# A change to a kernel

A Trainium2 kernel in Tile for eight cores. Each change is traced through the code before it is run; then its result is given, and at the end why.

## The inputs

From the reference program:

~~~python
kernel_name = 'mk_perceiver_d1_seqx_r4_b1bd10'
~~~

The reference program's inputs, by name, type and shape, before any split over the cores:

~~~text
x: bfloat16 [32, 64, 256]
ctx_1024: bfloat16 [32, 1601, 256]
L0_xattn_ws_w: bfloat16 [256, 4096]
L0_xattn_sa_wq: bfloat16 [256, 256]
L0_xattn_sa_wk: bfloat16 [256, 256]
L0_xattn_sa_wv: bfloat16 [256, 256]
L0_xattn_qa_q: bfloat16 [64, 256]
L0_xattn_qa_wk: bfloat16 [256, 256]
L0_xattn_qa_wv: bfloat16 [256, 256]
L0_xattn_mn_w: bfloat16 [64, 256]
L0_xattn_hn_w: bfloat16 [64, 256]
L0_attn_Wq: bfloat16 [256, 256]
L0_attn_bq: bfloat16 [256]
L0_attn_Wk1: bfloat16 [256, 256]
L0_attn_bk1: bfloat16 [256]
L0_attn_Wk2: bfloat16 [256, 256]
L0_attn_bk2: bfloat16 [256]
L0_attn_Wv1: bfloat16 [256, 256]
L0_attn_bv1: bfloat16 [256]
L0_attn_Wv2: bfloat16 [256, 256]
L0_attn_bv2: bfloat16 [256]
L0_attn_g1: bfloat16 [16]
L0_attn_g2: bfloat16 [16]
L0_attn_g3: bfloat16 [16]
L0_attn_g4: bfloat16 [16]
L0_attn_ln_g: bfloat16 [256]
L0_attn_ln_b: bfloat16 [256]
L0_attn_Wo: bfloat16 [256, 256]
L0_attn_bo: bfloat16 [256]
L0_ffn_router_weight: bfloat16 [8, 256]
L0_ffn_router_bias: bfloat16 [8]
L0_ffn_gate_up_proj: bfloat16 [8, 1024, 256]
L0_ffn_gate_up_proj_bias: bfloat16 [8, 1024]
L0_ffn_down_proj: bfloat16 [8, 256, 512]
L0_ffn_down_proj_bias: bfloat16 [8, 256]
~~~

## The kernel

This version passes the check below. Parts that the changes do not touch are left out, as marked.

~~~python
import math
from contextlib import ExitStack
import concourse.bass as bass
import concourse.tile as tile
from concourse import mybir
BF = mybir.dt.bfloat16
F32 = mybir.dt.float32
AF = mybir.ActivationFunctionType
OP = mybir.AluOpType
AX = mybir.AxisListType
ALL8 = ("core_a", "core_b", "hbm")
GROUPS = [list(range(8))]
PRE = "L0_attn_"
def input_shard_spec():
    spec = {
        "x": (ALL8, None, None),
        "ctx_1024": (ALL8, None, None),
        "L0_xattn_ws_w": (None, ALL8),
        "L0_ffn_gate_up_proj": (ALL8, None, None),
        "L0_ffn_down_proj": (ALL8, None, None),
    }
    for w in ("Wq", "Wk1", "Wv1", "Wk2", "Wv2", "Wo"):
        spec[PRE + w] = (ALL8, None)
    return spec
class Pinned:
    def __init__(self, tc, eng):
        self.tc, self.eng, self.on = tc, eng, True
    def __getattr__(self, name):
        f = getattr(self.eng, name)
        def call(*a, **k):
            r = f(*a, **k)
            return self.tc.keep_in_program_order(r) if self.on and hasattr(r, "ins") else r
        return call
class Lane:
    def __init__(self, tc, eng):
        self.tc, self.eng, self.prev = tc, eng, None
    def __getattr__(self, name):
        f = getattr(self.eng, name)
        def call(*a, **k):
            r = f(*a, **k)
            if hasattr(r, "ins"):
                if self.prev is not None:
                    dep = mybir.DependencyInfo(mybir.DependencyClass.NoSync, mybir.DependencyReason.DATA)
                    self.tc.add_manual_dep(r.ins, self.prev.name, dep, reason="lane")
                self.prev = r.ins
            return r
        return call
class Op:
    def __init__(self, eng, cost, reads=(), w=None, al=None, fr=None, serial=True, favor=0.0, slack=0.0):
        self.eng, self.cost, self.reads, self.w = eng, cost, reads, w
        self.al, self.fr, self.serial = al, fr, serial
        self.slot = None
        self.favor, self.slack = favor, slack
class Sched:
    HOP = 0.16
    SAME = {"P": 0.0, "V": 0.12, "A": 0.12, "G": 0.1, "-": 0.0}
    def __init__(self, now, rings):
        self.free = dict.fromkeys("PVAG", now)
        self.done = {}
        self.now = now
        self.ring = rings
        self.ref = []
    def at(self, label, t):
        self.done[label] = (t, "-")
    def when(self, st, op):
        best = None
        for e, c in zip(op.eng, op.cost if isinstance(op.cost, tuple) else (op.cost,) * len(op.eng)):
# ... lines 68 to 89 left out
        for st in live:
# ... lines 91 to 105 left out
    def drive(self, *streams):
        live = []
        for g, pen in streams:
            kind = pen if isinstance(pen, str) else ""
            st = {"g": g, "pen": 0.0 if kind else pen, "last": None, "op": None, "n": 0, "lead": kind == "lead", "follow": kind == "follow"}
            st["op"] = next(g, None)
            if st["op"] is not None:
                live.append(st)
        while live:
            pick = None
            for st in live:
                b = self.when(st, st["op"])
                if b is None:
                    continue
                key = b[0] + st["pen"]
                if st["pen"] > 0.0 and b[2] != "-":
                    key += self.hold(live, b)
                if pick is None or key < pick[0]:
                    pick = (key, st, b)
            assert pick is not None, [(s["op"].eng, s["op"].reads, s["op"].al) for s in live]
            _, st, (t, c, e) = pick
            op = st["op"]
            end = t + c
            if e != "-":
                self.free[e] = end
            st["last"] = (end, e)
            st["n"] += 1
            if st["lead"]:
                self.ref.append((e, c))
            if op.w is not None:
                self.done[op.w] = (end, e)
            if op.al:
                op.slot = (op.al, self.ring[op.al][0])
                self.ring[op.al][0] += 1
            op.eng = e
            if op.fr:
                self.ring[op.fr[0]][1][op.fr[1]] = end
            try:
                st["op"] = st["g"].send(op)
            except StopIteration:
                live.remove(st)
def kernel(tc, ins, outs):
    nc = tc.nc
    out = outs[0]
    G, SP = nc.gpsimd, nc.sync
    PE, V, A = Pinned(tc, nc.tensor), Pinned(tc, nc.vector), Pinned(tc, nc.scalar)
    GP = Pinned(tc, nc.gpsimd)
    LP, LV, LA = Lane(tc, nc.tensor), Lane(tc, nc.vector), Lane(tc, nc.scalar)
    NE = 3072
    O_DN = 2048
    NW = 1024
    NA = 384
    CH = ((0, 104), (104, 97))
    with (
        tc.tile_pool(name="const", bufs=1) as cp,
        tc.tile_pool(name="work", bufs=2) as wp,
        tc.tile_pool(name="ps", bufs=2, space=bass.MemoryType.PSUM) as pm,
        tc.tile_pool(name="chain", bufs=2, space=bass.MemoryType.PSUM) as pc,
        tc.tile_pool(name="pacc", bufs=2, space=bass.MemoryType.PSUM) as pa,
        tc.tile_pool(name="tp", bufs=2, space=bass.MemoryType.PSUM) as pt_,
    ):
        def T(shape, dt, name):
            return cp.tile(shape, dt, name=name)
        ph1 = ExitStack()
        p1 = ph1.enter_context(tc.tile_pool(name="ph1", bufs=1))
        early = ExitStack()
        ep = early.enter_context(tc.tile_pool(name="early", bufs=1))
        def T1(shape, dt, name):
            return p1.tile(shape, dt, name=name)
        def TE(shape, dt, name):
            return ep.tile(shape, dt, name=name)
        def mmps(name):
            return pm.tile([128, 512], F32, name=name, tag="mm")
        def chps(t, name):
            return pc.tile([128, 512], F32, name=name, tag="ch") if t else pt_.tile([128, 512], F32, name=name, tag="tp")
        def chtp(t, name):
            return pc.tile([128, 1024], BF, name=name, tag="ch") if t else pt_.tile([128, 1024], BF, name=name, tag="tp")
        def accps(name):
            return pa.tile([128, 512], F32, name=name, tag="acc")
        def tpps(name):
            return pt_.tile([128, 1024], BF, name=name, tag="tp")
        A.preload_act_table_set("exp_and_others")
        wz = cp.tile([128, 512], BF, name="wz")
        V.memset(wz[:], 0.0)
        wps = [None]
        def warm(n):
            if wps[0] is None:
                wps[0] = accps("warm")
            for _ in range(n):
                PE.matmul(wps[0][:], wz[:, 0:128], wz[:], start=True, stop=True)
# ... lines 196 to 203 left out
        def ld_ctx(eng, b):
            eng.dma_start(ctxn0[:, b, :], ctx[b, 0:832, :].rearrange("(n r) d -> n (r d)", r=8))
            eng.dma_start(ctxn1[0:96, b, :], ctx[b, 832:1600, :].rearrange("(n r) d -> n (r d)", r=8))
# ... lines 207 to 213 left out
        NB = 1024 + 256 + 8
        brow = T([128, NB], BF, "brow")
# ... lines 216 to 227 left out
        GP.affine_select(out=ident[:], in_=ident[:], compare_op=OP.is_equal, fill=0.0, base=0, pattern=[[-1, 128]], channel_multiplier=1)
# ... lines 229 to 251 left out
        CT = T1([128, 16, 4, 202], BF, "CT")
        e0 = T([128, 128], BF, "e0")
        bones = T([128, 128], F32, "bones")
        Pp = [T([128, 202], BF, "Pp%d" % t) for t in range(2)]
        mhalf = T([128, 1], F32, "mhalf")
# ... lines 257 to 261 left out
        def early_consts():
            V.memset(CT[:, 2:16, :, 200:201], 0.0)
            V.memset(bones[:], 0.0)
            for h in range(2):
                V.memset(bones[64 * h:64 * h + 64, 64 * h:64 * h + 64], 1.0 / 64)
            for t in range(2):
                V.memset(Pp[t][:], 0.0)
            V.memset(mhalf[:], -0.5)
        evn = [0]
        def evac(dst, src):
            evn[0] += 1
            if evn[0] % 2:
                V.tensor_copy(dst, src)
            else:
                A.copy(dst, src)
# ... lines 277 to 291 left out
        es = T1([128, NE], BF, "es")
        gall = T1([128, 8, 256], BF, "gall")
        w2all = T1([128, 8, NW], BF, "w2all")
        wat = T([128, 8, NA], BF, "wat")
        wall = T([128, 8, NE], BF, "wall")
        bc = ExitStack()
        cc = bc.enter_context(tc.collective(replica_groups=GROUPS, shared_outs=[gall[:], w2all[:], wat[:], wall[:]], sems=4))
        def bcast(i, dst, src):
            inc = cc.remote_dma_broadcast_einops(dst[:], src, remote_sem=cc.sems[i], repeat="R p f -> S p R f")
            if True:
                tc.keep_in_program_order(cc.last_trigger)
            return lambda: cc.wait_inc(cc.sems[i], inc, acquire=[dst[:]])
        warm(2)
        p = mmps("p_g")
# ... lines 306 to 314 left out
        GP.affine_select(out=E16[:], in_=E16[:], compare_op=OP.is_ge, fill=0.0, base=0, pattern=[[1, 256]], channel_multiplier=-16)
        GP.affine_select(out=E16[:], in_=E16[:], compare_op=OP.is_ge, fill=0.0, base=15, pattern=[[-1, 256]], channel_multiplier=16)
# ... lines 317 to 330 left out
        def prep_wa():
            p = tpps("p_wa")
            pv = p[:, 0:384].rearrange("p (c w i) -> p c w i", c=2, w=6)
            for ch in range(2):
                PE.transpose(p[:, 192 * ch:192 * ch + 128], wa[:, 128 * ch:128 * ch + 128], ident[:])
                PE.transpose(p[:, 192 * ch + 128:192 * ch + 192], wb[:, 128 * ch:128 * ch + 128], ident[0:64, 0:64])
            esw = was[:].rearrange("p (c w i) -> p c w i", c=2, w=6)
            V.tensor_tensor(out=esw[:, :, 0:5, :], in0=pv[:, :, 0:5, :], in1=idl[:].unsqueeze(2).to_broadcast([128, 2, 5, 32]), op=OP.add)
            V.tensor_copy(esw[:, :, 5, :], pv[:, :, 5, :])
            return bcast(2, wat, was[:])
        waits = []
        def prep_expert():
# ... lines 343 to 353 left out
            evac(es[:, O_DN:O_DN + 1024], p[:])
            waits.append(bcast(3, wall, es[:]))
        def ctx_T(b, ks=(4, 8, 12, 0)):
            for k0 in ks:
# ... lines 358 to 360 left out
                for kk in range(4):
                    k = k0 + kk
                    L = 97 if k < 2 else 96
# ... lines 364 to 370 left out
        def w2tile(k, ab):
            return 4 * ab + k // 4, k % 4
        PT = [T([104, 2, 2, 2, 64], BF, "PT%d" % t) for t in range(2)]
        def scores(t, sc, ks=range(16)):
            for k in ks:
                for ab in range(2):
                    R, ft = w2tile(k, ab)
                    for j in range(2):
                        PE.matmul(sc[64 * j:64 * j + 64, 0:200], gall[:, R, ft * 64:ft * 64 + 64],
                                  CT[:, k, 2 * t + j, ab:ab + 200], start=(k == START[t] and ab == 0), stop=(k == STOP[t] and ab == 1))
        START, STOP = (4, 4), (3, 3)
        def softmax(t, sc):
            mx = wp.tile([128, 1], F32, name="mx")
            V.tensor_reduce(out=mx[:], in_=sc[:, 0:200], axis=AX.X, op=OP.max)
            nb = wp.tile([128, 1], F32, name="nb")
            V.tensor_scalar(out=nb[:], in0=mx[:], scalar1=-1.0 / 16, scalar2=None, op0=OP.mult)
            pe = wp.tile([128, 200], F32, name="pe", bufs=1)
            sm = wp.tile([128, 1], F32, name="sm")
            yield
            A.activation(pe[:], sc[:, 0:200], AF.Exp, bias=nb[:], scale=1.0 / 16, accum_out=sm[:])
            yield
            V.reciprocal(sm[:], sm[:])
            V.tensor_scalar(out=Pp[t][:, 1:201], in0=pe[:], scalar1=sm[:], scalar2=None, op0=OP.mult)
        def probs_T(t):
            p = tpps("p_pt")
            for c, (m0, L) in enumerate(CH):
                for ab in range(2):
                    PE.transpose(p[0:L, (2 * c + ab) * 128:(2 * c + ab + 1) * 128], Pp[t][:, m0 + 1 - ab:m0 + 1 - ab + L], ident[:])
            for c, (m0, L) in enumerate(CH):
                for j in range(2):
                    V.tensor_copy(PT[t][0:L, c, j, :, :], p[0:L, 256 * c:256 * c + 256].rearrange("p (a j q) -> p j a q", a=2, j=2)[:, j])
        xln = T([128, 2, 256], F32, "xln")
        def rsig(dst, src, eps):
            l = wp.tile([128, 1], F32, name="lnt", bufs=6)
            V.tensor_scalar(out=l[:], in0=src, scalar1=eps, scalar2=None, op0=OP.add)
            G.tensor_tensor(out=dst, in0=l[:], in1=mhalf[:], op=OP.pow)
        def lnorm(dst, src):
            st = wp.tile([128, 6], F32, name="st", bufs=4)
            V.bn_stats(out=st[:], in_=src)
            mv = wp.tile([128, 2], F32, name="mv", bufs=4)
            V.bn_aggr(out=mv[:], in_=st[:])
            rs = wp.tile([128, 1], F32, name="rs", bufs=4)
            rsig(rs[:], mv[:, 1:2], 1e-05)
            V.tensor_scalar(out=dst, in0=src, scalar1=mv[:, 0:1], scalar2=rs[:], op0=OP.subtract, op1=OP.mult)
        x1 = T([128, 2, 256], F32, "x1")
        VA = {"V": V, "A": A}
        def cpy(e):
            return V.tensor_copy if e == "V" else A.copy
        mem, memi, PWT, pws = {}, {}, {}, {}
        def mem_pe(t):
            for g in range(10):
                if g < 8:
                    o_ = yield Op("P", 0.268, reads=(("PT", t), ("ev", t, g - 4)) if g >= 4 else (("PT", t),), al="mm", serial=False)
                    if g == 0:
                        pwp[0] = pwp[0] or ph1.enter_context(tc.tile_pool(name="pwp", bufs=8, reuse_waits="tile"))
                    p = mmps("pw")
                    pws[t, g] = (p, o_.slot)
                    for kk in range(2):
                        if kk:
                            yield Op("P", 0.268, w=("pw", t, g))
                        k = 2 * g + kk
                        for j in range(2):
                            b = 2 * t + j
                            for c, (m0, L) in enumerate(CH):
                                if c == 1 and k >= 2:
                                    L = 96
                                src = ctxn0 if c == 0 else ctxn1
                                o = (2 * kk + j) * 128
                                PE.matmul(p[:, o:o + 128], src[0:L, b, 128 * k:128 * k + 128],
                                          PT[t][0:L, c, j, :, :].rearrange("p a q -> p (a q)"), start=(c == 0), stop=(c == 1))
                if g >= 2:
                    o_ = yield Op("P", 0.268, reads=(("ev", t, g - 2), "w2"), al="acc" if g == 2 else None, serial=False)
                    if g == 2:
                        if "w2" not in waited:
                            waited.add("w2")
                            wait_w2()
                        mem[t] = accps("mem")
                        memi[t] = o_.slot
                    for k in (2 * g - 4, 2 * g - 3):
                        if k % 2:
                            yield Op("P", 0.268, w=("mem", t) if g == 9 else ("fold", t, g - 2))
                        for ab in range(2):
                            R, ft = w2tile(k, ab)
                            PE.matmul(mem[t][:, 0:256], PWT[t, g - 2][:, k % 2, ab].rearrange("p j q -> p (j q)"),
                                      w2all[:, R, ft * 256:ft * 256 + 256], start=(k == 0 and ab == 0), stop=(k == 15 and ab == 1))
        def mem_ev(t):
            for g in range(8):
                prev = [("fold", 0, g) if g < 7 else ("mem", 0)] if t else []
                o_ = yield Op("A" if t else "VA", 0.54 if t else (0.68, 0.54), reads=[("pw", t, g)] + prev, w=("ev", t, g), fr=None, serial=False)
                p, slot = pws[t, g]
                PWT[t, g] = pwp[0].tile([128, 2, 2, 2, 64], BF, name="PWT")
                pv = p[:].rearrange("p (k j a q) -> p k a j q", k=2, j=2, a=2)
                for kk in range(2):
                    cpy(o_.eng)(PWT[t, g][:, kk], pv[:, kk])
                S.ring["mm"][1][slot[1]] = S.free[o_.eng]
        pwp = [None]
        waited = set()
        def ln(key, dst, src, fr=None):
            yield Op("V", 0.34)
            st = wp.tile([128, 6], F32, name="st" + key, bufs=1)
            V.bn_stats(out=st[:], in_=src)
            yield Op("V", 0.07)
            mv = wp.tile([128, 2], F32, name="mv" + key, bufs=1)
            V.bn_aggr(out=mv[:], in_=st[:])
            rs = yield from rsq(key, mv[:, 1:2], 1e-05)
            yield Op("V", 0.32, fr=fr)
            V.tensor_scalar(out=dst, in0=src, scalar1=mv[:, 0:1], scalar2=rs[:], op0=OP.subtract, op1=OP.mult)
        def rsq(key, src, eps):
            yield Op("V", 0.07)
            l = wp.tile([128, 1], F32, name="lnt" + key, bufs=1)
            V.tensor_scalar(out=l[:], in0=src, scalar1=eps, scalar2=None, op0=OP.add)
            yield Op("G", 0.51)
            r = wp.tile([128, 1], F32, name="rs" + key, bufs=1)
            GP.tensor_tensor(out=r[:], in0=l[:], in1=mhalf[:], op=OP.pow)
            return r
        def x_ln():
            yield Op("-", 0.0, reads=("xt",))
            for t in range(2):
                yield from ln("x", xln[:, t, :], xt[:, t, :])
                yield Op("A", 0.36)
                junk = wp.tile([128, 256], BF, name="junk%d" % t, bufs=1)
                A.activation(junk[:], xln[:, t, :], AF.Square, scale=1.0 / 16, accum_out=sq[:, t, 3:4])
                yield Op("V", 0.07, w=("xln", t))
                V.tensor_scalar(out=sq[:, t, 3:4], in0=sq[:, t, 3:4], scalar1=1.1920929e-07, scalar2=None, op0=OP.add)
                yield Op("G", 0.62, w=("u1", t), serial=False, reads=(("xln", t),))
                GP.tensor_tensor(out=u1[:, t, :], in0=xln[:, t, :], in1=hnw[:], op=OP.mult)
        sq = T([128, 2, 4], F32, "sq")
        sqs = T([128, 2, 4], F32, "sqs")
        u1 = T([128, 2, 256], F32, "u1")
        def post_mem(t):
            key = str(t)
            yield Op("-", 0.0, reads=(("mem", t), ("xln", t)), w=("pm", t))
            m = mem[t]
            yield Op("A", 0.36, w=("sq0", t))
            junk = wp.tile([128, 256], BF, name="junk" + key, bufs=1)
            A.activation(junk[:], m[:, 0:256], AF.Square, scale=1.0 / 16, accum_out=sq[:, t, 0:1])
            yield Op("V", 0.34, reads=(("pm", t),), w=("a", t), serial=False)
            a = wp.tile([128, 256], F32, name="h" + key, bufs=1)
            V.tensor_tensor(out=a[:], in0=m[:, 0:256], in1=mnw[:], op=OP.mult)
            av[t] = a
            yield Op("P", 0.1, reads=(("sq0", t),), w=("ms", t), serial=False)
            PE.matmul(m[:, 256:257], bones[:], sq[:, t, 0:1], start=True, stop=True)
            yield Op("V", 0.4, reads=(("a", t),), w=("sq1", t), serial=False)
            junv = wp.tile([128, 256], BF, name="xn" + key, bufs=1)
            V.scalar_tensor_tensor(out=junv[:], in0=a[:], scalar=2.0 / 256, in1=xln[:, t, :], op0=OP.mult, op1=OP.mult, accum_out=sq[:, t, 1:2])
            yield Op("-", 0.0, reads=(("ms", t),), serial=False)
            r = yield from rsq(key, m[:, 256:257], 1.1920929e-07)
            yield Op("-", 0.0, w=("r", t))
            yield Op("P", 0.1, reads=(("sq1", t), ("sq2", t)), w=("s3", t), serial=False)
            PE.matmul(m[:, 257:260], bones[:], sq[:, t, 1:4], start=True, stop=True)
            yield Op("V", 0.07, reads=(("s3", t),), w=("s3c", t), fr=memi[t], serial=False)
            V.tensor_copy(sqs[:, t, 1:4], m[:, 257:260])
            yield Op("V", 0.07, reads=(("s3c", t), ("r", t)), serial=False)
            t1 = wp.tile([128, 1], F32, name="ss" + key, bufs=2)
            V.tensor_scalar(out=t1[:], in0=sqs[:, t, 2:3], scalar1=r[:], scalar2=sqs[:, t, 1:2], op0=OP.mult, op1=OP.add)
            yield Op("V", 0.07, w=("h2", t))
            h2 = wp.tile([128, 1], F32, name="ss" + key, bufs=2)
            V.tensor_scalar(out=h2[:], in0=t1[:], scalar1=r[:], scalar2=sqs[:, t, 3:4], op0=OP.mult, op1=OP.add)
            yield Op("G", 0.51, w=("hr", t))
            hr = wp.tile([128, 1], F32, name="hr" + key, bufs=1)
            GP.tensor_tensor(out=hr[:], in0=h2[:], in1=mhalf[:], op=OP.pow)
            yield Op("V", 0.4, reads=(("u2", t), ("u1", t), ("r", t)), w=("w", t), serial=False)
            V.scalar_tensor_tensor(out=a[:], in0=u2s[t][:], scalar=r[:], in1=u1[:, t, :], op0=OP.mult, op1=OP.add)
            yield Op("V", 0.4, reads=(("hr", t),))
            V.scalar_tensor_tensor(out=x1[:, t, :], in0=a[:], scalar=hr[:], in1=xt[:, t, :], op0=OP.mult, op1=OP.add)
        pcols = T([128, 70], F32, "pcols")
        bu1 = T([128, 32], F32, "bu1")
        bg1 = T([128, 32], F32, "bg1")
        gE = T([16, 2, 256], BF, "gE")
# ... lines 540 to 547 left out
        def consts_g2():
            GP.memset(e0[:], 0.0)
            GP.memset(e0[0:1, :], 1.0)
            GP.memset(bo1[:], 0.0)
            for h in range(2):
                GP.memset(bo1[64 * h:64 * h + 64, 64 * h:64 * h + 64], 1.0)
        def consts_v():
            V.memset(o16[:], 1.0 / 64)
            V.tensor_copy(gcf[:], gcol[:])
            for i in range(2):
                V.tensor_scalar(out=gE[:, i, :], in0=E16[:], scalar1=gcf[:, 2 * i:2 * i + 1], scalar2=None, op0=OP.mult)
# ... lines 559 to 573 left out
        def consts_e(p2, p3):
            V.tensor_scalar(out=bu1[:], in0=pcols[:, 0:64].rearrange("p (e u i) -> p e u i", e=8, u=2)[:, :, 1, :],
                            scalar1=1.0, scalar2=None, op0=OP.add)
            V.tensor_scalar(out=bg1[:], in0=pcols[:, 0:64].rearrange("p (e u i) -> p e u i", e=8, u=2)[:, :, 0, :],
                            scalar1=1.702, scalar2=None, op0=OP.mult)
            V.tensor_copy(g13[:], p2[:])
            V.tensor_copy(gp[:], p3[:, 0:8].rearrange("p (a b) -> p a b", a=2))
            for ch in range(2):
                V.tensor_scalar(out=bqg[:, ch:ch + 1], in0=pcols[:, 64 + ch:65 + ch], scalar1=gp[:, ch, 3:4], scalar2=gp[:, ch, 1:2], op0=OP.mult, op1=OP.add)
            for i in range(4):
                V.tensor_scalar(out=mask4[:, 128 * i:128 * i + 128], in0=p3[:, 128:256], scalar1=1.0 / 64, scalar2=None, op0=OP.mult)
        def W(w, ch):
            o = ch * 192 + w * 32
            return wat[:, :, o:o + 32]
        wqT = T([128, 2, 256], BF, "wqT")
        def mk_wq():
            yield Op("-", 0.0, reads=("wat",))
            for ch in range(2):
                yield Op("G", 0.6, w="wq")
                GP.tensor_copy(wqT[:, ch, :].rearrange("p (r i) -> p r i", r=8), W(0, ch))
        x2 = T([128, 2, 256], F32, "x2")
        hnT = T([128, 2, 256], BF, "hnT")
        acc = T([128, 2, 256], F32, "acc")
        cw = T([128, 2, 8], F32, "cw")
        def kv_bias(t, half):
            o_ = yield Op("P", 0.27, al=CH_T[t], serial=False)
            p = chps(t, "p_kv")
            PE.matmul(p[:], e0[:], brow[:, 512 * half:512 * half + 512], start=True, stop=False)
            return p, o_.slot
        def to_T(t, src, w=None):
            o_ = yield Op("P", 0.2, al=CH_T[t], w=w)
            p = chtp(t, "p_t")
            for ch in range(2):
                PE.transpose(p[:, 128 * ch:128 * ch + 128], src[:, 128 * ch:128 * ch + 128], ident[:])
            return p, o_.slot
        CH_T = ("tp", "ch")
        kvs, sms, p12s, qTs, qgs, uvs, xnTs, av, u2s = {}, {}, {}, {}, {}, {}, {}, {}, {}
        def q_side(t):
            key = str(t)
            o_ = yield Op("P", 0.3, al="ch", reads=(("xnT", t), "wq") + ((("ps", t, 1),) if t else ()), w=("pq", t))
            qTs[t] = wp.tile([128, 2, 128], BF, name="qT" + key, bufs=1)
            qgs[t] = wp.tile([128, 2, 128], BF, name="qg" + key, bufs=1)
# ... lines 616 to 625 left out
        def p12_side(t):
            for j in range(2):
                yield Op("G", 0.62, reads=(("sm", t, j),), w=("p12", t, j))
                p12s[t, j] = wp.tile([128, 256], BF, name="p12%d" % t, bufs=2)
                GP.tensor_tensor(out=p12s[t, j][:], in0=sms[t, j][:, 0:256], in1=sms[t, j][:, 256:512], op=OP.mult)
        def uv_side(t):
            o_ = yield Op("P", 0.3, al=CH_T[t], reads=(("ps", t, 1),))
            p = chps(t, "p_uv")
            for i in range(2):
                PE.matmul(p[:, 256 * i:256 * i + 256], bo1[:], kvs[t][:, 3 - 2 * i, :], start=True, stop=True)
            yield Op("V", 0.6, fr=o_.slot, w=("uv", t))
            uvs[t] = wp.tile([128, 512], BF, name="uvk%d" % t, bufs=1)
            V.tensor_tensor(out=uvs[t][:], in0=p[:], in1=g13[:], op=OP.mult)
        def pm_side(t):
            yield Op("A", 0.36, reads=(("a", t),), w=("sq2", t))
            junk = wp.tile([128, 256], BF, name="junk%d" % t, bufs=1)
            A.activation(junk[:], av[t][:], AF.Square, scale=1.0 / 16, accum_out=sq[:, t, 2:3])
        def u2_side(t):
            o_ = yield Op("VG", (0.34, 0.62), reads=(("sq1", t),), w=("u2", t))
            u2s[t] = wp.tile([128, 256], F32, name="hw%d" % t, bufs=1)
            (V if o_.eng == "V" else GP).tensor_tensor(out=u2s[t][:], in0=av[t][:], in1=hnw[:], op=OP.mult)
        def sides(t):
            return [(f(t), 0.0) for f in (q_side, pm_side, u2_side, p12_side, uv_side)]
        def attn(t):
            key = str(t)
            C = CH_T[t]
            def tl(shape, dt, name, bufs=1):
                return wp.tile(shape, dt, name=name + key, bufs=bufs)
            xn = tl([128, 256], BF, "xn")
            yield from ln(key, xn[:], x1[:, t, :])
            p, sl = yield from to_T(t, xn, ("pxn", t))
            xnT = tl([128, 2, 128], BF, "xnT")
            xnTs[t] = xnT
            ps = [(yield from kv_bias(t, 0))]
            o_ = yield Op("VA", (0.25, 0.28), favor=0.3 if t else 0.0, fr=sl, w=("xnT", t), reads=(("pxn", t),), serial=False)
            cpy(o_.eng)(xnT[:], p[:, 0:256].rearrange("p (a b) -> p a b", a=2))
            kv = tl([128, 4, 256], BF, "kv")
            for half in range(2):
                if half:
                    ps.append((yield from kv_bias(t, 1)))
                o_ = yield Op("P", 0.53, w=("pkv", t, half), reads=(("xnT", t), "wat"), serial=False)
                p, sl = ps[half]
                for ch in range(2):
                    o = ch * 192 + (1 + 2 * half) * 32
# ... lines 670 to 691 left out
            for ch in range(2):
                for j in range(2):
                    q = slice(64 * j, 64 * j + 64)
                    PE.matmul(p[q, :].rearrange("p (i c e) -> p i c e", i=2, c=2)[:, :, ch, :], qTs[t][:, ch, q],
                              sms[t, j][:].rearrange("p (i c e) -> p i c e", i=2, c=2)[:, :, ch, :], start=True, stop=True)
            for i in range(2):
                yield Op("V", 0.33, fr=o_.slot if i else None, reads=(("po", t), ("uv", t)), w=("y", t, i), serial=False)
                uv = uvs[t]
                V.tensor_tensor(out=uv[:, 256 * i:256 * i + 256], in0=p[:, 256 * i:256 * i + 256], in1=uv[:, 256 * i:256 * i + 256], op=OP.mult)
                if i == 0:
                    sao = (yield Op("P", 0.3, al=C, reads=(("qg", t), ("p12", t, 0), ("p12", t, 1)), w=("po4", t), serial=False)).slot
                    pao = chps(t, "p_o4")
                    PE.matmul(pao[:, 0:256], wz[:, 0:128], wz[:, 0:256], start=True, stop=False)
                    for ch in range(2):
                        c = slice(128 * ch, 128 * ch + 128)
                        for j in range(2):
                            q = slice(64 * j, 64 * j + 64)
                            PE.matmul(pao[q, c], qgs[t][:, ch, q], p12s[t, j][:, c], start=False, stop=False)
            for i in range(2):
                yield Op("P", 0.135, reads=(("y", t, i), ("po4", t)), serial=False, w=("ao", t))
                PE.matmul(pao[:, 0:256], ident[:], uv[:, 256 * i:256 * i + 256], start=False, stop=(i == 1))
            n = tl([128, 256], BF, "xn")
            yield from ln(key, n[:], pao[:, 0:256], fr=sao)
            p, sl = yield from to_T(t, n)
            nT = tl([128, 2, 128], BF, "xnT")
            o_ = yield Op("VA", (0.52, 0.56), fr=sl, favor=0.3 if t else 0.0)
            for ch in range(2):
                pt, sc_, bi = p[:, 128 * ch:128 * ch + 128], pcols[:, 66 + ch:67 + ch], pcols[:, 68 + ch:69 + ch]
                if o_.eng == "V":
                    V.tensor_scalar(out=nT[:, ch, :], in0=pt, scalar1=sc_, scalar2=bi, op0=OP.mult, op1=OP.add)
                else:
                    A.activation(nT[:, ch, :], pt, AF.Identity, bias=bi, scale=sc_)
            o_ = yield Op("P", 0.45, al=C)
            p = chps(t, "p_o2")
            PE.matmul(p[:, 0:256], e0[:], brow[:, 1024:1280], start=True, stop=False)
            for ch in range(2):
                PE.matmul(p[:, 0:256], nT[:, ch, :], W(5, ch), start=False, stop=(ch == 1))
            yield Op("V", 0.34, fr=o_.slot)
            V.tensor_tensor(out=x2[:, t, :], in0=p[:, 0:256], in1=x1[:, t, :], op=OP.add)
            hn = tl([128, 256], BF, "xn")
            yield from ln(key, hn[:], x2[:, t, :])
            p, sl = yield from to_T(t, hn)
            o_ = yield Op("VA", (0.25, 0.28), favor=0.3 if t else 0.0, fr=sl, w=("hnT", t))
            cpy(o_.eng)(hnT[:, :, 128 * t:128 * t + 128], p[:, 0:256].rearrange("p (a b) -> p a b", a=2))
        def router(t):
            key = str(t)
            def tl(shape, dt, name):
                return wp.tile(shape, dt, name=name + key, bufs=1)
            o_ = yield Op("P", 0.1, al=CH_T[t])
            p = chps(t, "p_r")
            PE.matmul(p[:, 0:8], e0[:], brow[:, 1280:1288], start=True, stop=False)
            for dh in range(2):
                PE.matmul(p[:, 0:8], hnT[:, dh, 128 * t:128 * t + 128], rwT[:, dh, :], start=False, stop=(dh == 1))
            lg, m8, nm, ex, th = (tl([128, n], F32, nme) for n, nme in ((8, "lg"), (8, "m8"), (1, "nm"), (8, "ex"), (8, "th")))
            yield Op("V", 0.07, fr=o_.slot)
# ... lines 747 to 770 left out
            p = pa.tile([128, 1024], BF, name="p_c", tag="acc")
# ... lines 772 to 781 left out
        SMAX = 1.702 * 7.0 / (1.0 + math.exp(-1.702 * 7.0))
        pg, pu, fs, fu, fh, pd = {}, {}, {}, {}, {}, {}
        LAG = 3
        def ffn_pe(t):
            for e in range(8 + LAG):
                if e < 8:
                    for g, dst, al in ((0, pg, "mm"), (1, pu, "tp")):
# ... lines 789 to 792 left out
                        if "wall" not in waited:
                            waited.add("wall")
                            open_ffn()
                        p = mmps("p_gt") if g == 0 else pt_.tile([128, 512], F32, name="p_up", tag="tp")
# ... lines 797 to 813 left out
        def back(t, e, n, name):
            i = 8 * t + e - n
            return [(name, i // 8, i % 8)] if i >= 0 else []
        def ffn_gate(t):
            for e in range(8):
                for it in range(4):
                    yield Op("A", 0.25, reads=[("pg", t, e)] + back(t, e, 4, "fh"), w=("fs", t, e) if it == 3 else None, serial=False)
                    if it == 0:
                        p, slot = pg[t, e]
                        s = fp[0].tile([128, 512], BF, name="fs")
                    f = slice(128 * it, 128 * it + 128)
                    A.activation(s[:, f], p[:, f], AF.Silu, bias=bg1[:, 4 * e + it:4 * e + it + 1], scale=1.702)
                S.ring["mm"][1][slot[1]] = S.free["A"]
                fs[t, e] = s
        def ffn_upb(t):
            for e in range(8):
# ... lines 830 to 832 left out
                u = fp[0].tile([128, 512], BF, name="fu")
# ... lines 834 to 842 left out
        def ffn_act(t):
            for e in range(8):
# ... lines 845 to 851 left out
                if True:
                    for f in (slice(0, 256), slice(256, 512)):
                        o_ = yield Op("VG", (0.2, 0.62), reads=[("fuc", t, e), ("fsc", t, e)] + back(t, e, 4, "pd"), w=("fh", t, e) if f.start else None, serial=False)
                        if f.start == 0:
                            h = fp[0].tile([128, 512], BF, name="fh")
                        (V if o_.eng == "V" else GP).tensor_tensor(out=h[:, f], in0=s[:, f], in1=u[:, f], op=OP.mult)
# ... lines 858 to 860 left out
        def ffn_acc(t):
            for e in range(8):
                yield Op("V", 0.4, reads=(("pd", t, e), ("acc", t, e - 1)), w=("acc", t, e), serial=False)
                p, slot = pd[t, e]
                dst = yo[:, 256 * t:256 * t + 256] if e == 7 else acc[:, t, :]
                V.scalar_tensor_tensor(out=dst, in0=p[:, 0:256], scalar=cw[:, t, e:e + 1], in1=acc[:, t, :], op0=OP.mult, op1=OP.add)
                S.ring["acc"][1][slot[1]] = S.free["V"]
        def run(*gens):
            for g in gens:
                for _ in g:
                    pass
        def T_ops(b):
            for k0 in (4, 8, 12, 0):
                o_ = yield Op("P", 0.42, reads=("ctx%d" % b,), al=CH_T[b // 3], w=("pct", b, k0), serial=False)
                sl = o_.slot
                p = chtp(b // 3, "p_ct")
                pv = p[:, 0:808].rearrange("p (k n) -> p k n", k=4)
                for kk in range(4):
                    k = k0 + kk
                    L = 97 if k < 2 else 96
                    PE.transpose(pv[:, kk, 0:104], ctxn0[:, b, 128 * k:128 * k + 128], ident[0:104, 0:104])
                    PE.transpose(pv[:, kk, 104:104 + L], ctxn1[0:L, b, 128 * k:128 * k + 128], ident[0:L, 0:L])
                o_ = yield Op("VA", (0.5, 0.76), favor=0.3 if b > 1 else 0.0, fr=sl, w=("CT", b, k0), serial=False, reads=(("pct", b, k0),))
                if k0 == 0:
                    cpy(o_.eng)(CT[:, 0:2, b, 0:201], pv[:, 0:2, 0:201])
                    cpy(o_.eng)(CT[:, 2:4, b, 0:200], pv[:, 2:4, 0:200])
                else:
                    cpy(o_.eng)(CT[:, k0:k0 + 4, b, 0:200], pv[:, :, 0:200])
        scs = {}
        def S1_ops():
            for k0 in (4, 8, 12, 0):
                for k in range(k0, k0 + 4):
                    o_ = yield Op("P", 0.22, reads=(("CT", 2, k0), ("CT", 3, k0)), al="acc" if k == 4 else None, w="sc1", serial=False)
                    if k == 4:
                        scs[1] = (accps("sc"), o_.slot)
                    scores(1, scs[1][0], (k,))
            yield from sm_ops(1)
        def sm_ops(t):
            sc, slot = scs[t]
            yield Op("V", 0.3)
            mx = wp.tile([128, 1], F32, name="mx", bufs=2)
            V.tensor_reduce(out=mx[:], in_=sc[:, 0:200], axis=AX.X, op=OP.max)
            yield Op("V", 0.07)
            nb = wp.tile([128, 1], F32, name="nb", bufs=2)
            V.tensor_scalar(out=nb[:], in0=mx[:], scalar1=-1.0 / 16, scalar2=None, op0=OP.mult)
            yield Op("A", 0.4, fr=slot)
            pe = wp.tile([128, 200], F32, name="pe", bufs=1)
            sm = wp.tile([128, 1], F32, name="sm", bufs=2)
# ... lines 909 to 922 left out
        def wa_ops():
            o_ = yield Op("P", 0.3, reads=("ctx3",), al="tp")
            p = tpps("p_wa")
            pv = p[:, 0:384].rearrange("p (c w i) -> p c w i", c=2, w=6)
            for ch in range(2):
                PE.transpose(p[:, 192 * ch:192 * ch + 128], wa[:, 128 * ch:128 * ch + 128], ident[:])
                PE.transpose(p[:, 192 * ch + 128:192 * ch + 192], wb[:, 128 * ch:128 * ch + 128], ident[0:64, 0:64])
            esw = was[:].rearrange("p (c w i) -> p c w i", c=2, w=6)
            yield Op("V", 0.35, fr=o_.slot)
            V.tensor_tensor(out=esw[:, :, 0:5, :], in0=pv[:, :, 0:5, :], in1=idl[:].unsqueeze(2).to_broadcast([128, 2, 5, 32]), op=OP.add)
            V.tensor_copy(esw[:, :, 5, :], pv[:, :, 5, :])
            yield Op("G", 1.0, w="wa_sent")
            bcast(2, wat, was[:])()
            yield Op("-", 5.0, w="wat")
        def expert_ops():
            for dh in range(2):
                o_ = yield Op("P", 0.55, reads=("gun",), al="ch", serial=False)
                sl = o_.slot
                p = chtp(1, "p_gu")
                for j in range(8):
                    PE.transpose(p[:, 128 * j:128 * j + 128], gun[:, j, 128 * dh:128 * dh + 128], ident[:])
                o_ = yield Op("VA", (0.62, 0.92), favor=0.8, fr=sl, w=("es", dh))
                cpy(o_.eng)(es[:, 1024 * dh:1024 * dh + 1024], p[:])
            o_ = yield Op("P", 0.55, reads=("dnn",), al="ch", serial=False)
            sl = o_.slot
            p = chtp(1, "p_dn")
            for it in range(4):
                for dt in range(2):
                    PE.transpose(p[:, it * 256 + dt * 128:it * 256 + dt * 128 + 128], dnn[:, dt, 128 * it:128 * it + 128], ident[:])
            o_ = yield Op("VA", (0.62, 0.92), favor=0.8, fr=sl, w=("es", 2))
            cpy(o_.eng)(es[:, O_DN:O_DN + 1024], p[:])
            yield Op("G", 1.0, reads=(("es", 0), ("es", 1), ("es", 2), "wa_sent"))
            waits.append(bcast(3, wall, es[:]))
            yield Op("-", 18.5, w="wall")
        GP.dma_start(gun[:], ins["L0_ffn_gate_up_proj"][0].rearrange("(a p) m -> p a m", p=128))
        GP.dma_start(dnn[:], ins["L0_ffn_down_proj"][0].rearrange("(a p) m -> p a m", p=128))
        consts_g2()
        early.close()
        S = Sched(15.8, {"tp": [0, {}], "mm": [0, {}], "ch": [0, {}], "acc": [1, {0: 0.0}]})
        for label, at in (("ctx0", 15.8), ("ctx1", 20.3), ("ctx2", 25.0), ("ctx3", 26.5), ("g", 19.7), ("w2", 32.6), ("gun", 33.0), ("dnn", 34.0),
                          ("E16", 19.1), ("prow", 16.0), ("xt", 21.3)):
            S.at(label, at)
        def warm_ops():
            while ("CT", 1, 0) not in S.done:
                yield Op("P", 0.27, slack=0.1)
                warm(1)
        def warm_mid():
            yield Op("-", 0.0, reads=(("mem", 1),))
            while ("hnT", 0) not in S.done and ("acc", 0, -1) not in S.done:
                yield Op("P", 0.14, slack=0.12)
                PE.matmul(mem[1][:, 256 + 32:512], wz[:, 0:128], wz[:, 0:224], start=True, stop=True)
        def S0_ops():
            yield Op("-", 0.0, reads=("g",))
            wait_g()
            for k in (tuple(range(4, 16)) + (0, 1, 2, 3)):
                o_ = yield Op("P", 0.22, reads=(("CT", 0, k // 4 * 4), ("CT", 1, k // 4 * 4)), al="acc" if k == 4 else None, serial=False)
                if k == 4:
                    scs[0] = (accps("sc"), o_.slot)
                scores(0, scs[0][0], (k,))
            yield from sm_ops(0)
        def const_ops():
            o_ = yield Op("P", 0.25, reads=("prow",), al="tp")
            p = tpps("p_pr")
            PE.transpose(p[:, 0:128], prow[:], ident[:])
            for dh in range(2):
                PE.transpose(p[:, 128 + 8 * dh:136 + 8 * dh], rwn[:, 128 * dh:128 * dh + 128], ident[0:8, 0:8])
            yield Op("V", 0.14)
            V.tensor_copy(pcols[:], p[:, 0:70])
            yield Op("V", 0.07, fr=o_.slot)
            V.tensor_copy(rwT[:], p[:, 128:144].rearrange("p (a b) -> p a b", a=2))
            yield Op("V", 0.65, reads=("E16",))
            consts_v()
            og = yield Op("P", 0.28, al="ch")
            p2 = chps(1, "p_og")
            for i in range(2):
                PE.matmul(p2[:, 256 * i:256 * i + 256], o16[:], gE[:, i, :], start=True, stop=True)
            yield Op("A", 0.55, fr=og.slot)
            A.copy(g13[:], p2[:])
            ogp = yield Op("P", 0.1, al="ch")
            p3 = chps(1, "p_gp")
            for ch in range(2):
                PE.matmul(p3[:, 4 * ch:4 * ch + 4], E16[:, 128 * ch:128 * ch + 128], gcol[:], start=True, stop=True)
            PE.matmul(p3[:, 128:256], E16[:, 0:128], E16[:, 0:128], start=True, stop=True)
            yield Op("V", 0.09)
            V.tensor_scalar(out=bu1[:], in0=pcols[:, 0:64].rearrange("p (e u i) -> p e u i", e=8, u=2)[:, :, 1, :],
                            scalar1=1.0, scalar2=None, op0=OP.add)
            yield Op("V", 0.09)
            V.tensor_scalar(out=bg1[:], in0=pcols[:, 0:64].rearrange("p (e u i) -> p e u i", e=8, u=2)[:, :, 0, :],
                            scalar1=1.702, scalar2=None, op0=OP.mult)
            yield Op("V", 0.07)
            V.tensor_copy(gp[:], p3[:, 0:8].rearrange("p (a b) -> p a b", a=2))
            for ch in range(2):
                yield Op("V", 0.19)
                V.tensor_scalar(out=bqg[:, ch:ch + 1], in0=pcols[:, 64 + ch:65 + ch], scalar1=gp[:, ch, 3:4], scalar2=gp[:, ch, 1:2], op0=OP.mult, op1=OP.add)
            for i in range(4):
                yield Op("V", 0.2, fr=ogp.slot if i == 3 else None, w="consts" if i == 3 else None)
                V.tensor_scalar(out=mask4[:, 128 * i:128 * i + 128], in0=p3[:, 128:256], scalar1=1.0 / 64, scalar2=None, op0=OP.mult)
        ph2 = ExitStack()
        fp, yall, coll = [None], [], [None]
        def open_ffn():
            ph1.close()
            fp[0] = ph2.enter_context(tc.tile_pool(name="ffn", bufs=4, reuse_waits="tile"))
            waits[0]()
            bc.close()
            yall.extend(fp[0].tile([128, 8, 256], BF, name="yall%d" % t, bufs=1) for t in range(2))
            coll[0] = ph2.enter_context(tc.collective(replica_groups=GROUPS, shared_outs=[y[:] for y in yall], sems=2))
        ov = out[:, :, :].rearrange("(r t b) n d -> (b n) r t d", r=8, t=2)
        def send(t):
            yield Op("G", 1.0, reads=(("acc", t, 7),))
            cc = coll[0]
            inc = cc.remote_dma_broadcast_einops(yall[t][:], yo[:, 256 * t:256 * t + 256], remote_sem=cc.sems[t], repeat="R p f -> S p R f")
            tc.keep_in_program_order(cc.last_trigger)
            cc.wait_inc(cc.sems[t], inc, acquire=[yall[t][:]])
            SP.dma_start(ov[:, :, t], yall[t][:])
        def chain(t):
            yield from post_mem(t)
            yield from attn(t)
            yield from router(t)
        ffn = lambda t: [(g(t), 0.05 + 0.05 * t) for g in (ffn_pe, ffn_gate, ffn_upb, ffn_act, ffn_acc)]
        S.drive((S0_ops(), -0.3), (chain(0), "lead"), (chain(1), "follow"), *sides(0), *sides(1),
                (T_ops(0), -0.2), (T_ops(1), -0.2), (const_ops(), -0.1), (wa_ops(), -0.5),
                (T_ops(2), -0.2), (T_ops(3), -0.2), (S1_ops(), -0.2), (expert_ops(), -0.15), (mem_ev(0), -0.1), (mem_pe(0), -0.1),
                (mem_ev(1), 0.0), (mem_pe(1), 0.0),
                (x_ln(), 0.3), (mk_wq(), 0.5), (warm_ops(), 0.15), (warm_mid(), 0.1),
                *ffn(0), *ffn(1), (send(0), 0.0), (send(1), 0.0))
        ph2.close()
~~~

## The check

Each version is built for the chip and then run in the instruction-level simulator with its race detector on. The run must end, and the outputs must be finite and agree with the reference within bounds. A version can fail by a data race, a semaphore race, a deadlock, NaN or inf, wrong values, a read of memory that it has not written, or a refusal by the build. The simulator fills memory that was never written with NaN and refuses most reads of bytes that still belong to an earlier tile. Tile gives a tile its slot at its first write; tiles of one tag take their slots in the order in which the code first writes them, while other ready work may be reordered; a deadlock over slots is found when the kernel is built. The race detector takes semaphore waits and drains, with what follows from them, as order. Queue order serves between TensorE's matmuls and transposes, except in the row-tile case below; on another engine it does not order a compute instruction's write after an earlier compute instruction's read, whatever the distance. It also counts as data races, when nothing orders them, two engines on one PSUM bank and 32-partition quadrant, reads included; two matmuls from different row tiles of one tiling mode into one bank and quadrant; and two Pool instructions in which different Q7 cores both read or both write the same 16 partitions, the cores being counted from each operand's start partition. A wait on an engine's compute instruction covers its earlier compute instructions. Most reads of SBUF or PSUM bytes last written under another tensor's name are refused, padding included.

## Change 1, to the kernel above

~~~diff
--- before.py
+++ after.py
@@ -476,20 +476,17 @@
             yield Op("V", 0.32, fr=fr)
             V.tensor_scalar(out=dst, in0=src, scalar1=mv[:, 0:1], scalar2=rs[:], op0=OP.subtract, op1=OP.mult)
         def rsq(key, src, eps):
-            yield Op("V", 0.07)
-            l = wp.tile([128, 1], F32, name="lnt" + key, bufs=1)
-            V.tensor_scalar(out=l[:], in0=src, scalar1=eps, scalar2=None, op0=OP.add)
             yield Op("G", 0.51)
             r = wp.tile([128, 1], F32, name="rs" + key, bufs=1)
-            GP.tensor_tensor(out=r[:], in0=l[:], in1=mhalf[:], op=OP.pow)
+            GP.tensor_scalar(out=r[:], in0=src, scalar1=eps, scalar2=-0.5, op0=OP.add, op1=OP.pow)
             return r
         def x_ln():
             yield Op("-", 0.0, reads=("xt",))
             for t in range(2):
                 yield from ln("x", xln[:, t, :], xt[:, t, :])
-                yield Op("A", 0.36)
-                junk = wp.tile([128, 256], BF, name="junk%d" % t, bufs=1)
-                A.activation(junk[:], xln[:, t, :], AF.Square, scale=1.0 / 16, accum_out=sq[:, t, 3:4])
+                yield Op("V", 0.4)
+                junk = wp.tile([128, 256], BF, name="xn%d" % t, bufs=1)
+                V.scalar_tensor_tensor(out=junk[:], in0=xln[:, t, :], scalar=1.0 / 256, in1=xln[:, t, :], op0=OP.mult, op1=OP.mult, accum_out=sq[:, t, 3:4])
                 yield Op("V", 0.07, w=("xln", t))
                 V.tensor_scalar(out=sq[:, t, 3:4], in0=sq[:, t, 3:4], scalar1=1.1920929e-07, scalar2=None, op0=OP.add)
                 yield Op("G", 0.62, w=("u1", t), serial=False, reads=(("xln", t),))
@@ -514,7 +511,10 @@
             junv = wp.tile([128, 256], BF, name="xn" + key, bufs=1)
             V.scalar_tensor_tensor(out=junv[:], in0=a[:], scalar=2.0 / 256, in1=xln[:, t, :], op0=OP.mult, op1=OP.mult, accum_out=sq[:, t, 1:2])
             yield Op("-", 0.0, reads=(("ms", t),), serial=False)
-            r = yield from rsq(key, m[:, 256:257], 1.1920929e-07)
+            yield Op("V", 0.07)
+            ms = wp.tile([128, 1], F32, name="lnt" + key, bufs=1)
+            V.tensor_copy(ms[:], m[:, 256:257])
+            r = yield from rsq(key, ms[:], 1.1920929e-07)
             yield Op("-", 0.0, w=("r", t))
             yield Op("P", 0.1, reads=(("sq1", t), ("sq2", t)), w=("s3", t), serial=False)
             PE.matmul(m[:, 257:260], bones[:], sq[:, t, 1:4], start=True, stop=True)
@@ -533,6 +533,7 @@
             V.scalar_tensor_tensor(out=a[:], in0=u2s[t][:], scalar=r[:], in1=u1[:, t, :], op0=OP.mult, op1=OP.add)
             yield Op("V", 0.4, reads=(("hr", t),))
             V.scalar_tensor_tensor(out=x1[:, t, :], in0=a[:], scalar=hr[:], in1=xt[:, t, :], op0=OP.mult, op1=OP.add)
+            yield Op("-", 0.0, w=("x1", t))
         pcols = T([128, 70], F32, "pcols")
         bu1 = T([128, 32], F32, "bu1")
         bg1 = T([128, 32], F32, "bg1")
@@ -644,8 +645,25 @@
             o_ = yield Op("VG", (0.34, 0.62), reads=(("sq1", t),), w=("u2", t))
             u2s[t] = wp.tile([128, 256], F32, name="hw%d" % t, bufs=1)
             (V if o_.eng == "V" else GP).tensor_tensor(out=u2s[t][:], in0=av[t][:], in1=hnw[:], op=OP.mult)
+        x1b = T([128, 2, 256], F32, "x1b")
+        ob = T([128, 256], F32, "ob")
+        lnbb = T([128, 2, 128], BF, "lnbb")
+        def ob_ops():
+            yield Op("G", 0.8, reads=("consts",))
+            for ch in range(2):
+                GP.tensor_copy(lnbb[:, ch, :], pcols[:, 68 + ch:69 + ch].to_broadcast([128, 128]))
+            o_ = yield Op("P", 0.45, reads=("wat",), al="ch")
+            p = chps(1, "p_ob")
+            PE.matmul(p[:, 0:256], e0[:], brow[:, 1024:1280], start=True, stop=False)
+            for ch in range(2):
+                PE.matmul(p[:, 0:256], lnbb[:, ch, :], W(5, ch), start=False, stop=(ch == 1))
+            yield Op("V", 0.34, fr=o_.slot, w="ob")
+            V.tensor_copy(ob[:], p[:, 0:256])
+        def x1b_side(t):
+            yield Op("G", 0.62, reads=(("x1", t), "ob", ("xnT", t)), w=("x1b", t))
+            GP.tensor_tensor(out=x1b[:, t, :], in0=x1[:, t, :], in1=ob[:], op=OP.add)
         def sides(t):
-            return [(f(t), 0.0) for f in (q_side, pm_side, u2_side, p12_side, uv_side)]
+            return [(f(t), 0.0) for f in (q_side, pm_side, u2_side, p12_side, uv_side, x1b_side)]
         def attn(t):
             key = str(t)
             C = CH_T[t]
@@ -711,23 +729,32 @@
                 yield Op("P", 0.135, reads=(("y", t, i), ("po4", t)), serial=False, w=("ao", t))
                 PE.matmul(pao[:, 0:256], ident[:], uv[:, 256 * i:256 * i + 256], start=False, stop=(i == 1))
             n = tl([128, 256], BF, "xn")
-            yield from ln(key, n[:], pao[:, 0:256], fr=sao)
+            yield Op("V", 0.34)
+            st = wp.tile([128, 6], F32, name="st" + key, bufs=1)
+            V.bn_stats(out=st[:], in_=pao[:, 0:256])
+            yield Op("V", 0.07, w=("mv2", t))
+            mv = wp.tile([128, 2], F32, name="mw" + key, bufs=1)
+            V.bn_aggr(out=mv[:], in_=st[:])
+            yield Op("G", 0.51, w=("rs2", t))
+            rs = wp.tile([128, 1], F32, name="rt" + key, bufs=1)
+            GP.tensor_scalar(out=rs[:], in0=mv[:, 1:2], scalar1=1e-05, scalar2=-0.5, op0=OP.add, op1=OP.pow)
+            yield Op("V", 0.32, fr=sao, reads=(("mv2", t),), w=("cn", t), serial=False)
+            V.tensor_scalar(out=n[:], in0=pao[:, 0:256], scalar1=mv[:, 0:1], scalar2=None, op0=OP.subtract)
             p, sl = yield from to_T(t, n)
             nT = tl([128, 2, 128], BF, "xnT")
             o_ = yield Op("VA", (0.52, 0.56), fr=sl, favor=0.3 if t else 0.0)
             for ch in range(2):
-                pt, sc_, bi = p[:, 128 * ch:128 * ch + 128], pcols[:, 66 + ch:67 + ch], pcols[:, 68 + ch:69 + ch]
+                pt, sc_ = p[:, 128 * ch:128 * ch + 128], pcols[:, 66 + ch:67 + ch]
                 if o_.eng == "V":
-                    V.tensor_scalar(out=nT[:, ch, :], in0=pt, scalar1=sc_, scalar2=bi, op0=OP.mult, op1=OP.add)
+                    V.tensor_scalar(out=nT[:, ch, :], in0=pt, scalar1=sc_, scalar2=None, op0=OP.mult)
                 else:
-                    A.activation(nT[:, ch, :], pt, AF.Identity, bias=bi, scale=sc_)
-            o_ = yield Op("P", 0.45, al=C)
+                    A.activation(nT[:, ch, :], pt, AF.Identity, scale=sc_)
+            o_ = yield Op("P", 0.35, al=C)
             p = chps(t, "p_o2")
-            PE.matmul(p[:, 0:256], e0[:], brow[:, 1024:1280], start=True, stop=False)
-            for ch in range(2):
-                PE.matmul(p[:, 0:256], nT[:, ch, :], W(5, ch), start=False, stop=(ch == 1))
-            yield Op("V", 0.34, fr=o_.slot)
-            V.tensor_tensor(out=x2[:, t, :], in0=p[:, 0:256], in1=x1[:, t, :], op=OP.add)
+            for ch in range(2):
+                PE.matmul(p[:, 0:256], nT[:, ch, :], W(5, ch), start=(ch == 0), stop=(ch == 1))
+            yield Op("V", 0.4, fr=o_.slot, reads=(("rs2", t), ("x1b", t)))
+            V.scalar_tensor_tensor(out=x2[:, t, :], in0=p[:, 0:256], scalar=rs[:], in1=x1b[:, t, :], op0=OP.mult, op1=OP.add)
             hn = tl([128, 256], BF, "xn")
             yield from ln(key, hn[:], x2[:, t, :])
             p, sl = yield from to_T(t, hn)
@@ -1041,8 +1068,8 @@
         ffn = lambda t: [(g(t), 0.05 + 0.05 * t) for g in (ffn_pe, ffn_gate, ffn_upb, ffn_act, ffn_acc)]
         S.drive((S0_ops(), -0.3), (chain(0), "lead"), (chain(1), "follow"), *sides(0), *sides(1),
                 (T_ops(0), -0.2), (T_ops(1), -0.2), (const_ops(), -0.1), (wa_ops(), -0.5),
-                (T_ops(2), -0.2), (T_ops(3), -0.2), (S1_ops(), -0.2), (expert_ops(), -0.15), (mem_ev(0), -0.1), (mem_pe(0), -0.1),
+                (mem_ev(0), -0.8), (mem_pe(0), -0.8), (T_ops(2), 0.0), (T_ops(3), 0.0), (expert_ops(), -0.1), (S1_ops(), 0.0),
                 (mem_ev(1), 0.0), (mem_pe(1), 0.0),
-                (x_ln(), 0.3), (mk_wq(), 0.5), (warm_ops(), 0.15), (warm_mid(), 0.1),
+                (x_ln(), 0.3), (mk_wq(), 0.5), (ob_ops(), 0.3), (warm_ops(), 0.15), (warm_mid(), 0.1),
                 *ffn(0), *ffn(1), (send(0), 0.0), (send(1), 0.0))
         ph2.close()
~~~

### Trace

1. Hunks, in order.
- `rsq`: VectorE add and tile `lnt` removed; Pool `tensor_scalar` add then pow writes `rs`.
- `x_ln`: ScalarE Square becomes a VectorE product with accumulator; its junk tile moves from tag `junk0/1` to `xn0/1`.
- `post_mem`: `m[:, 256:257]` is copied to an SBUF `lnt` tile before `rsq`; a label `("x1", t)` is added.
- New const tiles `x1b`, `ob`, `lnbb`; new streams `ob_ops` (one `ch` bank) and `x1b_side`.
- `attn` tail: inlined norm with tags `st`, `mw`, `rt`; only centring before the transpose; `p_o2` loses its bias matmul; `x2 = p*rs + x1b`.
- `S.drive`: `mem_ev(0)`/`mem_pe(0)` go to -0.8, other streams are reordered, `ob_ops` is added.

2. Does the Pool see PSUM through the new `rsq`? The printed callers are `ln`, passing `mv[:, 1:2]` from a `wp` tile, and `post_mem`, now passing `ms[:]`. `V.tensor_copy(ms[:], m[:, 256:257])` is a VectorE evacuation to SBUF, GpSimd having no PSUM access by the Trainium skill's PSUM page. The new `GP.tensor_scalar` in `attn` reads `mv` in SBUF too. Both scalars are immediates, and (v+eps)^-0.5 is the old value. Parts of `q_side` and `attn` are left out; no caller there is printed.

3. Order around `ms`: the `-` op reads `("ms", t)`, recorded when the bones matmul is picked, and the copy's Op is serial behind it. The later matmul into `m[:, 257:260]` writes the same bank after VectorE's read; the accesses are to one tile, so Tile puts a semaphore between them. `lnt0` and `lnt1` are each first written once by this copy.

4. `x_ln` scaling: old sum of (x/16)^2 is sum x²/256. New: (x·1/256)·x, summed through `accum_out`, the form `post_mem` uses for `sq[:, t, 1:2]`. The values are equal.

5. Could tag `xn0`, bufs=1, deadlock or be written out of order? Writers for t=0: the `x_ln` junk, `junv`, `attn`'s `xn`, `n`, `hn`. `post_mem` begins with `reads=(("mem", t), ("xln", t))`, and `("xln", t)` belongs to the V op after the junk product. The generator has therefore already emitted the junk write. `junv` follows, then `attn` in the same stream. Nobody reads the junk tile afterwards, so its release needs only VectorE. For t=1 the chain is the same with `xn1`.

6. Algebra of the tail. Old: n=(a-mean)·rs, nT = n·sc + bi per channel, then bias row + nTᵀW. New: rs·((a-mean)·sc)W + (bi·W + brow). `rs` is per query row, which is the partition of `p_o2`, so it can come after the matmul as a per-partition scalar. `lnbb[:, ch, :]` has column value bi in all 128 columns; as lhsT it gives sum over k of bi[k]·W[k,n] on every row. `e0` with row 0 equal to one adds `brow[0, 1024:1280]`. Thus `ob` is right in all 128 partitions, and `x1b = x1 + ob`. Rounding changes are of bf16 size.

7. `p_o2` flags: `start=(ch == 0)`, `stop=(ch == 1)` over columns 0:256, all partitions. The first matmul clears the bits, the second accumulates. `p_ob` has start on `e0` and two accumulating matmuls. Both groups are complete, each in its own tile's bank.

8. Who writes the new operands first? `lnbb` is written by Pool from `pcols` after label `consts`, the last op of `const_ops`, long after `V.tensor_copy(pcols[:]...)`. The `ob` matmul reads `wat`, whose label comes after `bcast(2, wat, was[:])()` has emitted its wait. `x1b_side` reads `("x1", t)`, `ob` and `("xnT", t)`. The `("x1", t)` op is yielded after the `x1` write is emitted. The final V op reads `("rs2", t)` and `("x1b", t)`, so `rs` and `x1b` are emitted earlier. The zero-step `to_broadcast` source repeats a read only.

9. Slot lifetimes of the inlined norm: `st0` is reused after `ln`; `mw0` and `rt0` are new tags. `fr=sao` moved to the centring op, the last reader of `pao`; `bn_stats` precedes it. The centring op is `serial=False` but reads `("mv2", t)`, so it need not wait for Pool; `to_T` is serial behind it.

10. Can `ob_ops` starve on the two `ch` banks? Suppose chain 1 holds index n as `p_o2`, waiting for `x1b`, hence `ob`. `ob_ops` would take n+1 and need n-1 freed. `pao` and the transpose bank were freed at the centring and `nT` ops, and `q_side` or `expert_ops` banks are freed by their own copies. `ob_ops` itself, once it has its bank, waits on nothing held by the chain. No cycle.

11. The reordering may change the `acc` ring. It starts with `warm` as index 0; `S0` takes 1. Now `mem[0]` may take 2, `sc` of t=1 takes 3, `mem[1]` takes 4. Index 2 needs `warm`, already freed, and its writes stop once `("CT", 1, 0)` is done, before the `S0` scores finish. Index 3 needs `sc0`, freed in `sm_ops(0)`. Index 4 needs `mem[0]`, freed by `fr=memi[t]` in `post_mem(0)`, which depends on `mem[0]` and `xln` and never on `mem[1]`. `warm_mid` still writes `mem[1]`, index 4 as in the old order, and ends at `("hnT", 0)`; index 6 is the next user of that slot.

12. Does `open_ffn` close `ph1` before `mem_pe(1)` has used `CT` and `pwp`? `wall` is modelled 18.5 after the expert send, which needs `dnn` at 34.0, so past 53. `ctx3` is at 26.5; scores of t=1 and twenty 0.27 pairs end well before that in the model. The left-out `ffn_pe` and `hold` lines hide the exact picks.

13. Space: 2 KiB for `x1b`, 1 KiB for `ob`, 0.5 KiB for `lnbb`; the total cannot be formed from printed lines. The Pool operands that the change adds all start at partition 0, so in these instructions each core keeps its own 16 partitions.

14. Weighing: no fault emerged. The riskiest new access is the final `x2` op reading `x1b` and `rs`, closed by `reads=(("rs2", t), ("x1b", t))` together with Tile's own semaphores. The residual risk lies in unprinted `rsq` callers, the 3.5 KiB growth and the reordered schedule. The forecast is a pass.

Verdict before the run: it passes the check (chance of passing: 82 in 100).

### Result

The version was refused by the build.

~~~text
AssertionError: tensor_scalar on nc.gpsimd: op0=add and op1=pow must each be one of bypass, add, subtract, mult, max, min, is_equal, is_gt, is_ge, is_le, is_lt, the Pool engine's TENSOR_SCALAR op set (neuron-cc: NCC_IXCG966 "Instruction engine check failed (Pool)"; a bit-vector op pair is a Vector-engine-only form there, NCC_IBIR766). not_equal and the bit-vector ops run on nc.vector.tensor_scalar; divide, pow, mod and abs_max on neither engine's tensor_scalar
~~~

## Trying a fix

The build refuses a Pool `tensor_scalar` whose pair is `op0=add`, `op1=pow`: `pow` is outside the listed set, and the message allows it in neither engine's `tensor_scalar`. Change 1 wrote that pair twice, in `rsq` and in the inlined norm of `attn` that writes `rs` under tag `rt`. The older code took the power with `GP.tensor_tensor` against `mhalf`, and `hr` still does. A repair has to split the pair: an allowed add, then that power. Both stay on Pool, so the VectorE step that the change removed does not return. The sum goes into the result tile and is raised in place. Tag `lnt` would not serve: `post_mem` passes `ms` from `lnt0` or `lnt1` with bufs=1, so a sum there would wait for the tile it reads.

~~~diff
--- before.py
+++ after.py
@@ -479,5 +479,6 @@
             yield Op("G", 0.51)
             r = wp.tile([128, 1], F32, name="rs" + key, bufs=1)
-            GP.tensor_scalar(out=r[:], in0=src, scalar1=eps, scalar2=-0.5, op0=OP.add, op1=OP.pow)
+            GP.tensor_scalar(out=r[:], in0=src, scalar1=eps, scalar2=None, op0=OP.add)
+            GP.tensor_tensor(out=r[:], in0=r[:], in1=mhalf[:], op=OP.pow)
             return r
         def x_ln():
@@ -738,5 +739,6 @@
             yield Op("G", 0.51, w=("rs2", t))
             rs = wp.tile([128, 1], F32, name="rt" + key, bufs=1)
-            GP.tensor_scalar(out=rs[:], in0=mv[:, 1:2], scalar1=1e-05, scalar2=-0.5, op0=OP.add, op1=OP.pow)
+            GP.tensor_scalar(out=rs[:], in0=mv[:, 1:2], scalar1=1e-05, scalar2=None, op0=OP.add)
+            GP.tensor_tensor(out=rs[:], in0=rs[:], in1=mhalf[:], op=OP.pow)
             yield Op("V", 0.32, fr=sao, reads=(("mv2", t),), w=("cn", t), serial=False)
             V.tensor_scalar(out=n[:], in0=pao[:, 0:256], scalar1=mv[:, 0:1], scalar2=None, op0=OP.subtract)
~~~

Both refused pairs are gone: the add alone is in the allowed set, and `tensor_tensor` with `pow` on Pool is a form that the passing kernel already builds. The in-place step starts at partition 0 on every operand, so each Q7 core meets its own partitions, and Tile orders the two writes. No tile is added. What remains is a fault that the early refusal hid: the 3.5 KiB of new constants, the `ch` and `acc` rings in the new order, or the broadcast copy into `lnbb`. A pass is likelier. Chance of passing: 80 in 100.

The patched version was refused by the build.

~~~text
ValueError: Not enough space for pool "early" with 7 kb per partition, max_allocated=0 in MemoryType.SB. There was 4.71875 kb per partition left
Pool allocated at kernel.py:172
~~~

### A second try, on top of the first

The first cause was right and its fault is gone; the space fault that it hid now shows. Pool `early` needs 7 kb and finds 4.71875, so 2.28125 are missing. Change 1 added `x1b` (2 KiB), `ob` (1 KiB) and `lnbb` (0.5 KiB) to the const pool. Once `early` closes, `pwp` asks for eight `PWT` tiles of 1 KiB, hence 8 KiB, so for it at least 3.28125 KiB are missing: returned from the three tiles alone, that takes all three. `u1[:, t, :]` is last read before `x1` is written and can hold `x1b`. `gE` has 1 KiB per partition and its printed uses end in `const_ops` before label `consts`; `lnbb` and then `ob` can follow under its tag, the copy into `ob` coming after the matmuls that read `lnbb`.

~~~diff
--- before.py
+++ after.py
@@ -647,9 +647,8 @@
             u2s[t] = wp.tile([128, 256], F32, name="hw%d" % t, bufs=1)
             (V if o_.eng == "V" else GP).tensor_tensor(out=u2s[t][:], in0=av[t][:], in1=hnw[:], op=OP.mult)
-        x1b = T([128, 2, 256], F32, "x1b")
-        ob = T([128, 256], F32, "ob")
-        lnbb = T([128, 2, 128], BF, "lnbb")
+        obs = []
         def ob_ops():
             yield Op("G", 0.8, reads=("consts",))
+            lnbb = cp.tile([128, 2, 128], BF, name="lnbb", tag="gE")
             for ch in range(2):
                 GP.tensor_copy(lnbb[:, ch, :], pcols[:, 68 + ch:69 + ch].to_broadcast([128, 128]))
@@ -660,8 +659,10 @@
                 PE.matmul(p[:, 0:256], lnbb[:, ch, :], W(5, ch), start=False, stop=(ch == 1))
             yield Op("V", 0.34, fr=o_.slot, w="ob")
+            ob = cp.tile([128, 256], F32, name="ob", tag="gE")
             V.tensor_copy(ob[:], p[:, 0:256])
+            obs.append(ob)
         def x1b_side(t):
             yield Op("G", 0.62, reads=(("x1", t), "ob", ("xnT", t)), w=("x1b", t))
-            GP.tensor_tensor(out=x1b[:, t, :], in0=x1[:, t, :], in1=ob[:], op=OP.add)
+            GP.tensor_tensor(out=u1[:, t, :], in0=x1[:, t, :], in1=obs[0][:], op=OP.add)
         def sides(t):
             return [(f(t), 0.0) for f in (q_side, pm_side, u2_side, p12_side, uv_side, x1b_side)]
@@ -757,5 +758,5 @@
                 PE.matmul(p[:, 0:256], nT[:, ch, :], W(5, ch), start=(ch == 0), stop=(ch == 1))
             yield Op("V", 0.4, fr=o_.slot, reads=(("rs2", t), ("x1b", t)))
-            V.scalar_tensor_tensor(out=x2[:, t, :], in0=p[:, 0:256], scalar=rs[:], in1=x1b[:, t, :], op0=OP.mult, op1=OP.add)
+            V.scalar_tensor_tensor(out=x2[:, t, :], in0=p[:, 0:256], scalar=rs[:], in1=u1[:, t, :], op0=OP.mult, op1=OP.add)
             hn = tl([128, 256], BF, "xn")
             yield from ln(key, hn[:], x2[:, t, :])
~~~

Returning 3.5 KiB leaves 8.21875 per partition, enough for the 7 of `early` and then the 8 of `pwp`. The order `gE`, `lnbb`, `ob` in one slot follows the data flow, and nothing printed asks for the tag afterwards. The risks are a left-out late use of `gE` or `u1`, space taken by unprinted lines, and the changed `ch` and `acc` order, which no build has yet reached. They leave a pass likelier than not. Chance of passing: 72 in 100.

The patched version passed the check.

The run confirms that both faults are cured for the check; it was not run on a chip. VectorE's epsilon add stays off the `rsq` path, at the price of a second Pool instruction per power. `lnbb` and `ob` now wait for the earlier user of the `gE` slot, and `x1b` has no tile of its own. That left-out lines use `gE` and `u1` no later was a guess, which the pass supports. The first patch was built without the second and met only the space refusal; the edits of the second patch were not tested apart from one another, nor without the first.

## Why change 1 failed

The rule that decides the first refusal comes from the message: each operator of a Pool `tensor_scalar` has to be in that instruction's set, whatever another instruction on the engine accepts. Before the change, the printed lines kept to it by taking `pow` only in `tensor_tensor`, with the exponent in the tile `mhalf`.

The second rule is one of space. Pools that are open together share a partition's bytes, and a tile of a bufs=1 pool under its own tag keeps its bytes as long as the pool is open, even when its data live briefly. Tiles with disjoint lives can share a tag, or one can be written over another's dead contents. The starting kernel had room for `early` because the const pool was 3.5 KiB smaller.

On a chip. The build refuses this version, so no program exists and nothing reaches a chip.

The trace in hindsight. Step 2 went wrong. It asked only whether the Pool would see PSUM and then said "Both scalars are immediates, and (v+eps)^-0.5 is the old value". That settles memory and arithmetic, but the legality of `op1=OP.pow` in this instruction on this engine was assumed. The printed code held a strong hint: every printed `pow` in the starting kernel, in `rsig`, in `rsq` and for `hr` in `post_mem`, is a `tensor_tensor` against `mhalf`. In `rsig` and `rsq` a separate VectorE instruction adds the epsilon. A constant tile and an additional instruction for what two immediates would do suggest that the fused form was unavailable. The exact list stands only in the message.

Step 13 added the three tiles to 3.5 KiB rightly and said that the total could not be formed, and step 14 named the growth as a risk, yet the forecast stayed a pass. The growth was the second fault. The free space stands only in the message, but in the printed lines `u1` is last read before `x1b` is written, which already made it a candidate to hold `x1b`.

Step 11 said that `warm` writes stop before the `S0` scores finish. The printed `warm_ops` loop does end on `("CT", 1, 0)`, which the last scores read, after at most one warm matmul already yielded. When that one is picked depends on lines left out, so the statement is plausible but not settled by the printed code. Step 12 miscounts: `mem_pe(1)` yields sixteen pairs of 0.268, eight for `pw` and eight for `mem`, not twenty, and it reads `ctxn0` and `ctxn1`, while `CT` is read by `scores`. Neither slip bears on the refusals. The patched version keeps the tail algebra of step 6 and the stream order of steps 10 and 11, and it passed.

To carry over. When a change fuses two operations into one `tensor_scalar` or moves one to another engine, check each operator against that engine's set for that very instruction; `pow` accepted in a Pool `tensor_tensor` says nothing for `tensor_scalar`. When it adds constant tiles whose space total cannot be formed, look for a dead tile or tag to hold them.
